# A change to a kernel

A Trainium2 kernel in raw Bass for eight cores. Each change is traced through the code before it is run; then its result is given, and at the end why.

## The inputs

From the reference program:

~~~python
kernel_name = 'mk_seq_preln_d1_jaxref_1024_325dd4'
def setup_inputs(seed: int = 0):
    np.random.seed(seed)
    _w = jnp.asarray
    def _L0_attn_setup():
        import jax, jax.numpy as jnp
        import numpy as np
        DIM = 1024
        HEADS = 16
        GROUPS = 4
        DIM_HEAD = 64
        INNER = HEADS * DIM_HEAD
        KV_DIM = 2 * DIM_HEAD * GROUPS
        B, N = (4, 2048)
        EPS = 1e-06
        def _layernorm(x, scale, bias, eps=EPS):
            mu = jnp.mean(x, axis=-1, keepdims=True)
            var = jnp.mean(jnp.square(x - mu), axis=-1, keepdims=True)
            return (x - mu) * jax.lax.rsqrt(var + eps) * scale + bias
        key = jax.random.key(seed)
        ks = jax.random.split(key, 10)
        lecun = lambda k, shape: jax.random.normal(k, shape, jnp.float32) * (1.0 / np.sqrt(shape[0]))
        return {'x': jax.random.normal(ks[0], (B, N, DIM), jnp.float32), 'ln_scale': jnp.ones((DIM,), jnp.float32), 'ln_bias': jnp.zeros((DIM,), jnp.float32), 'Wq': lecun(ks[1], (DIM, INNER)), 'Wkv': lecun(ks[2], (DIM, KV_DIM)), 'qn_scale': jnp.ones((DIM_HEAD,), jnp.float32), 'qn_bias': jnp.zeros((DIM_HEAD,), jnp.float32), 'kn_scale': jnp.ones((DIM_HEAD,), jnp.float32), 'kn_bias': jnp.zeros((DIM_HEAD,), jnp.float32), 'Wout': lecun(ks[3], (INNER, DIM))}
    _L0_attn_in = _L0_attn_setup()
    def _L0_ffn_setup():
        import jax, jax.numpy as jnp
        import numpy as np
        EMBED_DIM = 1024
        HIDDEN = 4 * EMBED_DIM
        BATCH, SEQ = (4, 4096)
        EPS = 1e-05
        def _quant_weight(w):
            s = jnp.clip(jnp.mean(jnp.abs(w)), EPS, None)
            wq = jnp.clip(jnp.round(w / s), -1.0, 1.0) * s
            return w + jax.lax.stop_gradient(wq - w)
        def _quant_act(x):
            scale = 127.0 / jnp.clip(jnp.max(jnp.abs(x), axis=-1, keepdims=True), EPS, None)
            xq = jnp.clip(jnp.round(x * scale), -128.0, 127.0) / scale
            return x + jax.lax.stop_gradient(xq - x)
        def _bitlinear(x, w):
            return jnp.einsum('bsi,oi->bso', _quant_act(x), _quant_weight(w))
        key = jax.random.key(seed)
        k1, k2, k3 = jax.random.split(key, 3)
        x = jax.random.normal(k1, (BATCH, SEQ, EMBED_DIM), dtype=jnp.float32)
        w1 = jax.random.normal(k2, (HIDDEN, EMBED_DIM), dtype=jnp.float32) * (1.0 / np.sqrt(EMBED_DIM))
        w2 = jax.random.normal(k3, (EMBED_DIM, HIDDEN), dtype=jnp.float32) * (1.0 / np.sqrt(HIDDEN))
        return {'x': x, 'w1': w1, 'w2': w2}
    _L0_ffn_in = _L0_ffn_setup()
    _d = {
        "L0_attn_x": _L0_attn_in["x"],
        "L0_attn_ln_scale": _L0_attn_in["ln_scale"],
        "L0_attn_ln_bias": _L0_attn_in["ln_bias"],
        "L0_attn_Wq": _L0_attn_in["Wq"],
        "L0_attn_Wkv": _L0_attn_in["Wkv"],
        "L0_attn_qn_scale": _L0_attn_in["qn_scale"],
        "L0_attn_qn_bias": _L0_attn_in["qn_bias"],
        "L0_attn_kn_scale": _L0_attn_in["kn_scale"],
        "L0_attn_kn_bias": _L0_attn_in["kn_bias"],
        "L0_attn_Wout": _L0_attn_in["Wout"],
        "L0_ffn_w1": _L0_ffn_in["w1"],
        "L0_ffn_w2": _L0_ffn_in["w2"],
    }
    _x0 = _d["L0_attn_x"]
    _d["L0_attn_x"] = jax.random.normal(jax.random.fold_in(jax.random.key(seed), 1), (16, 2048, 1024), dtype=_x0.dtype)
    del _x0
    return _d
~~~

## The kernel

This version passes the check below. Parts that the changes do not touch are left out, as marked.

~~~python
import numpy as np
import ml_dtypes
from contextlib import ExitStack
import concourse.bass as bass
import concourse.mybir as mybir
from concourse.bass_utils import run_bass_kernel_spmd
from concourse.alu_op_type import AluOpType as OP
F32 = mybir.dt.float32
BF16 = mybir.dt.bfloat16
F16 = mybir.dt.float16
F8 = mybir.dt.float8e4
I32 = mybir.dt.int32
AF = mybir.ActivationFunctionType
AX = mybir.AxisListType
NSEQ, N, D, NH, NG, DH, HID = 2, 2048, 1024, 16, 4, 64, 4096
NT = NSEQ * N // 128
NB = NSEQ * N // 512
RND = 1536.0
SPLIT = 1.9375 / 0.5
SIGN_AND_TWO = -0x3F3F3F40
TABLES = "natural_log_exp_and_others"
SLOTS = {"SG": 6, "LK": 8, "LX": 4, "LAO": 2, "OUT": 4, "SPL": 4, "HTD": 2}
DMA = ("CONST", "SG", "SH", "LK", "LX", "LAO", "AOS", "OUT", "SPL", "LXT", "WRO", "WRQ", "WQS", "WOS", "YTD", "HTD")
TILES = {1: (0, 3), 2: (3, 7), 3: (7, 11), 4: (11, 15), 5: (15, 19), 6: (19, 23), 7: (23, 27), 8: (27, 32)}
STAGE = {2: 4, 3: 8, 4: 12, 5: 16, 6: 20}
SH_SLOT = (0, 1, 2, 3, 0, 1, 2, 4, 0, 1, 4, 0, 4, 0, 4, 0)
PROLOGUE_BANKS = tuple(range(6))
STEADY_BANKS = (0, 1)
TAIL_BANKS = tuple(range(8))
DIRECT = 27
PE_JOBS = ("XT", "KV", "KT", "Q", "QT", "WO", "F1", "F2", "WS")
SHARED = ("XN", "XTE", "KVE", "QE", "WA")
STARTUP = {
    "pe": """
        XT0.0 XT0.1 XT0.2 XT0.3 KV0 KV+0 KV1 KV+1 KV2 KV3 KV+2 KV+3 XT1.0 XT1.1 XT1.2 XT1.3 Q0.0 Q0.1 Q+0.0
        Q1.0 Q+0.1 Q1.1 Q+1.0 Q+1.1 XT2.0 XT2.1 XT2.2 KV4 XT2.3 KV+4 KV5 KT0 KV+5 KV6 Q2.0 KV+6 Q2.1 Q+2.0
        KV7 Q+2.1 Q3.0 KV+7 Q+3.0 Q3.1 QT0 Q+3.1 XT3.0 XT3.1 QT1 XT3.2 XT3.3 QT2 KV8 KV+8 KV9 KT1 KV10 KV+9
        KV11 KV+10 QT3 KV+11 S S S PV S PV KV12 S KV+12 KV13 S KV+13 KV14 S KV15 KV+14 PV KV+15 KT2 S PV
        XT4.0 PV PV S PV S PV XT4.1 XT4.2 S PV XT4.3 KT3 S PV KV16 KV+16 S PV S PV XT5.0 KV17 S PV XT5.1
        KV+17 S PV S PV XT5.2 S PV XT5.3 S KV18 PV S PV KV+18 KV19 S PV S PV KV+19 S PV S PV XT6.0 XT6.1 S PV
        XT6.2 XT6.3 S PV S PV S PV S PV S PV S PV S PV S PV S PV KV20 S PV S PV KV21 S PV S PV KV+20 S PV S
# ... lines 42 to 62 left out
    "dve": """
        BN0 BN1 BN2 BN3 BND0 NM0 WKC0 BNE0 WKC1 BN4 XTE0.3 BN5 BN6 WQM0 BN7 WQM1 NM1 WQM2 XN5 WQM3 BN8 XTE1.3
        BN9 KRD0 BN10 KRD1 BN11 KRD2 BN12 NM2 KRD3 BN13 XN10 QE1.1 BN14 QRD0 BN15 KVE4 QN0 QRD1 KRD4 NM3 KRD5
        XN15 KVE6 QN1 QE2.0 KRD6 QE2.1 KTE0 QE3.0 QRD2 QTE0 KRD7 QN2 QTE1 XTE3.2 QRD3 QTE2 KVE8 QN3 KRD8 KTE1
        BN16 KRD9 BN17 QTE3 KRD10 BN18 KRD11 BN19 BN20 NM4 BN21 KVE12 BN22 XN18 KRD12 BN23 KRD13 KVE15 KRD14
        KTE2 KRD15 BN24 NM5 BN25 XTE4.2 BN26 KTE3 XN23 XN20 BN27 KRD16 WA1.0 XTE5.1 NM6 KVE17 WA1.1 NRM0 XN25
        XN27 KRD17 KVE18 WA1.5 BN28 KRD18 BN29 XTE6.1 BN30 XTE6.3 BN31 KRD19 WA1.2 NM7 WA1.7 XN30 WA1.4 NRM1
        WA1.3 WA1.6 KVE20 KRD20 WA1.8 KRD21 KVE22 WA1.11 KRD22 WA1.10 KRD23 KTE4 NRM2 WA1.13 XTE7.3 WA1.12
        WA1.9 WA0.1 KVE24 KRD24 KVE25 WA0.2 KRD25 WA1.14 KRD26 WA0.3 NRM3 KTE5 KRD27 WA0.0 WA1.15 WA0.8 KRD28
        WA0.4 KRD29 WA0.5 KTE6 KVE30 WA0.7 NRM4 KRD30 KVE31 WA0.6 KRD31 WA0.9 WSE1 QE4.0 WA0.12 QE4.1 WA0.11
        QRD4 NRM5 QE5.0 QE5.1 QN4 KTE7 QRD5 WA0.14 QN5 QE6.0 WA0.15 QE6.1 WA0.10 QRD6 WA0.13 QE7.0 QE7.1 NRM6
        QN6 QRD7 QTE4 WSE0 QN7 QTE5 WT0.0 QTE6 WT0.1 QTE7
    """,
    "pool": """
        ONES0 XN2 XN1 XN3 KSQ0 KSQ1 WQC0 WQC1 WQC2 WQC3 KSQ2 KSQ3 XN11 QSQ0 KN0 KN1 KN2 KN3 QSQ1 KSQ4 KSQ5
        XN12 XN14 KSQ6 XN13 QSQ2 KSQ7 QSQ3 KN4 KN5 KN6 KN7 KSQ8 KSQ9 KSQ10 KSQ11 KN8 KN9 KN10 KN11 XN16 XN17
        KSQ12 XN19 KSQ13 KSQ14 KSQ15 KN12 KN13 KN14 KN15 XN21 XN22 KSQ16 KSQ17 XN24 XN26 KSQ18 KSQ19 XN28
        XN31 XN29 KN16 KN17 KN18 KN19 KSQ20 KSQ21 KSQ22 KSQ23 KN20 KN21 KN22 KN23 KSQ24 KSQ25 KSQ26 KSQ27
        KN24 KN25 KN26 KN27 KSQ28 KSQ29 KSQ30 KSQ31 KN28 KN29 KN30 KN31 QSQ4 QSQ5 QSQ6 QSQ7
    """,
    "sp": """
        LK0 LK1 LK2 LK3 CONST0 SG0 SG1 LK4 LK5 LK6 LK7 SG2 SG3 SG4 SG5 LK8 LK9 LK10 LK11 LK12 LK13 LK14 LK15
        SPL1 SG6 SG7 SG8 SPL2 SG9 LK16 LK17 LK18 LK19 LK20 LK21 LK22 LK23 SPL3 WOS0 WQS0 LK24 LK25 LK26 LK27
        SG11 SG10 SPL4 SG14 SG15 SG12 LK28 LK29 LK30 LK31 SPL5 SG17 SPL6 SG13 SG16 SH7 SG18 SG21 SG20 SG23
        SG22 SG19 SG27 SPL7 SG28 SG24 SG29 SG26 SG25 SG34 SG30 SG31 SG33 SG32 SG35 LXT1 SH0 SG38 SG37 SG40
        SG36 SG39 SG41 SG48 SG49
    """,
}
def chunk(j):
    return 10 + j if j < 6 else j - 6
class Plan:
    def __init__(self):
        self.order = {e: [] for e in ("pe", "act", "dve", "pool", "sp")}
        self.count = {}
        self.value = {}
        self.bank = {}
        self.before = {}
        self.held = {}
        self.banks = PROLOGUE_BANKS
        self.first = {}
        self.turn = 0
        self.due = []
        self.now = 0
    def put(self, engine, kind, *ix):
        name = kind + (str(ix[-1] % SLOTS[kind]) if kind in SLOTS else
                       str(SH_SLOT[ix[-1]]) if kind == "SH" else "_" + engine if kind in SHARED else "")
        self.count[name] = self.count.get(name, 0) + 1
        self.value[(kind, *ix)] = (name, self.count[name] * (16 if kind in DMA else 1))
        self.order[engine].append((kind, *ix))
        if kind in PE_JOBS:
            k = self.banks[self.turn % len(self.banks)]
            self.turn += 1
            self.bank[(kind, *ix)] = k
            self.before[(kind, *ix)] = self.held.get(k)
            self.held[k] = (kind, *ix)
    def at(self, delay, engine, kind, *ix):
        self.due.append((self.now + delay, engine, kind, *ix))
    def flush(self, until=None):
        left = []
        for k, (when, *job) in enumerate(self.due):
            if until is not None and tuple(until) in self.value:
                left = left + self.due[k:]
                break
            if when <= self.now or until is not None:
                self.put(*job)
            else:
                left.append((when, *job))
        self.due = left
    def need(self, *job):
        if job not in self.value:
            self.flush(until=job)
        assert job in self.value, job
def make_plan():
    pl = Plan()
    put, at = pl.put, pl.at
    def tick():
        pl.now += 1
        pl.flush()
    def gap(cost):
        return (cost, list)
    def q(T, h, k=None):
# ... lines 144 to 146 left out
            put("pe", "Q", T, h)
        if k == 0:
            return
        pl.order["pe"].append(("Q+", T, h))
        put("dve", "QE", T, h)
        if h == 1:
            put("pool", "QSQ", T)
            at(2, "dve", "QRD", T)
            at(3, "act", "RQ", T)
            at(4, "dve", "QN", T)
    def qt(T):
        pl.need("QN", T)
        put("pe", "QT", T)
        put("dve", "QTE", T)
    def lao(T):
        put("sp", "LAO", T)
    def wo(T, h, k):
        if k == 0:
            pl.need("LX", T)
            if T and h == 0:
                pl.need("YQ", T - 1)
            put("pe", "WO", T, h)
            return
        pl.order["pe"].append(("WO+", T, h))
        put("dve", "WOE", T, h)
        if h == 1:
            put("dve", "MV3", T)
            put("dve", "AM3", T)
            at(2, "act", "R3", T)
            at(3, "dve", "YQ", T)
    def ytd(T):
        pl.need("YQ", T)
        put("sp", "YTD", T)
    def f1(T, n, k):
        if k == 0:
            if T and n == 0:
                pl.need("HQ", T - 1, 1)
            put("pe", "F1", T, n)
            return
# ... lines 186 to 200 left out
    def htd(T, h):
        pl.need("HQ", T, h)
        put("sp", "HTD", T, h)
    def htd2(T):
        return [(0.0, htd, T, 0), (0.0, htd, T, 1)]
    def f2(T, h, k):
        if k == 0:
            put("pe", "F2", T, h)
        else:
            pl.order["pe"].append(("F2+", T, h, k))
        if k == 7:
            put("dve", "F2E", T, h)
            if h == 1:
                put("sp", "OUT", T)
                if T + 4 < NT:
                    at(1, "sp", "LX", T + 4)
    def F1(T):
        return [(1.0, f1, T, n, k) for n in range(8) for k in (0, 1)]
    def F2(T):
        return [(1.0, f2, T, h, k) for h in (0, 1) for k in range(8)]
    def Q(T):
        return [(1.0, q, T, h, k) for h in (0, 1) for k in (0, 1)]
    def WO(T):
        return [(1.0, wo, T, h, k) for h in (0, 1) for k in (0, 1)]
# ... lines 225 to 240 left out
    REFILL = [(0, r) for r in range(2, 16)] + [(1, r) for r in range(16)]
# ... lines 242 to 253 left out
            at(3, "sp", "LX", 2)
            at(3, "sp", "LX", 3)
    for engine in pl.order:
        startup(engine)
    stream = 0
    for p in range(1, NB + 1):
        jobs = []
        A = 4 * (p + 1)
        if p == 1:
            put("sp", "LXT", 2)
            jobs += [gap(4.5)] + Q(8) + Q(9) + Q(10) + [(0.6, qt, 8)] + Q(11) + [(0.6, qt, 9)]
            jobs += [(0.0, put, "sp", "WRO", 1), (0.0, put, "sp", "LX", 0), (0.0, put, "sp", "LX", 1)]
            jobs += [gap(3.0), (0.6, qt, 10), gap(4.0), (0.0, lao, 0), (0.0, lao, 1), (0.6, qt, 11), gap(3.0)]
            jobs += WO(0) + [gap(1.0)] + WO(1) + [gap(2.5), (0.0, ytd, 0), gap(2.0)] + F1(0) + [(0.0, ytd, 1), (0.0, lao, 2)]
            jobs += [gap(1.0)] + F1(1) + [gap(2.0)] + WO(2) + htd2(0)
            jobs += [(0.0, lao, 3), gap(4.0)] + F2(0)[:8] + [(0.0, ytd, 2)] + F2(0)[8:] + htd2(1)
            jobs += WO(3) + F1(2) + F2(1)[:8] + [(0.0, ytd, 3)] + F2(1)[8:] + htd2(2)
        elif p < NB:
            for T in range(*TILES[p]):
                new = T == TILES[p][0]
# ... lines 274 to 355 left out
    def __init__(self, q, plan, sems):
        self.q, self.plan, self.sems, self.passed = q, plan, sems, {}
    def wait_ge(self, *job):
        name, value = self.plan.value[job]
        if self.passed.get(name, 0) < value:
            self.q.wait_ge(self.sems[name], value)
            self.passed[name] = value
def build_program(detect_races=True):
# ... lines 364 to 367 left out
    x_in = nc.dram_tensor("x", [NSEQ * N, D], F32, kind="ExternalInput").ap()
    wq_in = nc.dram_tensor("wq", [D, D], F32, kind="ExternalInput").ap()
    wkv_in = nc.dram_tensor("wkv", [D, 512], F32, kind="ExternalInput").ap()
    wout_in = nc.dram_tensor("wout", [D, D], F32, kind="ExternalInput").ap()
    w1t_in = nc.dram_tensor("w1t", [D, HID], F32, kind="ExternalInput").ap()
    w2t_in = nc.dram_tensor("w2t", [HID, D], F32, kind="ExternalInput").ap()
    ln2_in = nc.dram_tensor("ln2", [128, 16], F32, kind="ExternalInput").ap()
    qkn_in = nc.dram_tensor("qkn", [128, 4], F32, kind="ExternalInput").ap()
    qkr_in = nc.dram_tensor("qkr", [128, 256], F32, kind="ExternalInput").ap()
    idb_in = nc.dram_tensor("idb", [128, 128], BF16, kind="ExternalInput").ap()
    ones_in = nc.dram_tensor("ones", [128, 128], F32, kind="ExternalInput").ap()
    y_out = nc.dram_tensor("y", [NSEQ * N, D], F32, kind="ExternalOutput").ap()
    scr_x = nc.dram_tensor("scr_x", [NB, 128, 4096], BF16).ap()
    scr_ao = nc.dram_tensor("scr_ao", [NB, 128, 4096], BF16).ap()
    scr_wq = nc.dram_tensor("scr_wq", [128, 8192], BF16).ap()
    scr_wo = nc.dram_tensor("scr_wo", [128, 8192], BF16).ap()
    def sb(name, width, dt):
        return es.enter_context(nc.sbuf_tensor(name, [128, width], dt))[:]
    W1f = sb("W1", 8 * HID, F8)
    W1 = W1f.rearrange("p (c w) -> p c w", w=HID)
    WOB = W1f.bitcast(BF16)[:, 8192:16384]
    W2f = sb("W2", 32 * D, F8)
    W2 = W2f.rearrange("p (c w) -> p c w", w=D)
    WR = sb("WR", 8192, BF16)
    WRc = WR.rearrange("p (c w) -> p c w", w=D)
    K = sb("K", 2 * 2 * N, BF16).rearrange("p (s g n) -> p s g n", s=2, g=2)
    V = sb("V", 2 * 4 * 16 * 65, BF16).rearrange("p (s g k d) -> p s g k d", s=2, g=4, k=16)
    QB = [sb(f"QB{i}", 4096, BF16) for i in range(2)]
    QBc = [a.rearrange("p (c w) -> p c w", w=512) for a in QB]
    WKV = QBc[1]
    Pf = sb("P", 4 * 1024, BF16)
    P = Pf.rearrange("p (k w) -> p k w", w=1024)
    AOf = sb("AO", 4 * 1024, BF16)
    AO = AOf.rearrange("p (t w) -> p t w", w=1024)
    XS = sb("XS", 2 * 1024, F32).rearrange("p (k w) -> p k w", w=1024)
    XSb = XS.rearrange("p k w -> p (k w)").bitcast(BF16)
    AOT = XSb[:, 2048:4096].rearrange("p (k c w) -> p k c w", k=2, c=8)
    XQ = sb("XQ", 1024, F32)
    X2 = sb("X2", 4 * 1024, F32).rearrange("p (k w) -> p k w", w=1024)
    XC = sb("XC", 1024, F32)
    YB = sb("YB", 1024, F32)
    YQ = YB.bitcast(F16)[:, 0:1024]
    YQB = YB.bitcast(BF16)[:, 0:1024]
    YT = YB.bitcast(BF16)[:, 1024:2048].rearrange("p (c w) -> p c w", w=128)
    KR = YB.rearrange("p (k w) -> p k w", w=256)
    KS = XC.rearrange("p (k w) -> p k w", w=256)
    H = sb("H", HID, F32)
    HQ = sb("HQ", HID, F16)
    XN = HQ.bitcast(BF16).rearrange("p (t w) -> p t w", w=1024)
    HT = sb("HT", HID, BF16)
    HTc = [a.rearrange("p (c w) -> p c w", w=128) for a in (HT, Pf)]
    HQB = HQ.bitcast(BF16)
    XT = [a.rearrange("p (c w) -> p c w", w=512) for a in (QB[0], HT, Pf, HT, XSb, HT, XSb, HT)]
    SG = [W2f.bitcast(F32)[:, 2048 * k:2048 * k + 2048] for k in range(4)] + \
        [H[:, 2048 * k:2048 * k + 2048] for k in range(2)]
    SH = [HT.bitcast(F32), SG[3], SG[2], SG[1], X2[:, 2:4].rearrange("p k w -> p (k w)")]
    XK8 = [X2[:, k] for k in range(4)] + [W1f.bitcast(F32)[:, 1024 * k:1024 * k + 1024] for k in range(4)]
    XK = [XK8[T % (8 if T < 28 else 4)] for T in range(NT)]
    QH = sb("QH", 2 * 1024, BF16).rearrange("p (k w) -> p k w", w=1024)
    KH = XC.bitcast(BF16)[:, 1024:2048].rearrange("p (t w) -> p t w", w=256)
    idb = sb("c_idb", 128, BF16)
    ones = sb("c_ones", 128, F32)
# ... lines 430 to 433 left out
    def col(name, width):
        cols[name] = sb("s_" + name, width, F32)
        return cols[name]
# ... lines 437 to 453 left out
    rq = col("rq", 32)
# ... lines 455 to 461 left out
    PSf = es.enter_context(nc.psum_tensor("PS", [128, 2 * 1024], F32))[:]
    PS = PSf.rearrange("p (k w) -> p k w", w=1024)
    PV = es.enter_context(nc.psum_tensor("PV", [128, 1024], F32))[:]
    PA = es.enter_context(nc.psum_tensor("PA", [128, 1024], F32))[:]
    PVr = PV.rearrange("p (r w) -> p r w", w=512)
    def bank(dt, *job):
        k = pl.bank[job]
        area, k = (PA, k) if k < 2 else (PSf, k - 2) if k < 6 else (PV, k - 6)
        return area[:, 512 * k:512 * k + 512] if dt == F32 else \
            area.bitcast(dt)[:, 1024 * k:1024 * k + 1024]
    CONSUMER = {"S": "EXP", "PV": "NRM", "XT": "XTE", "KV": "KVE", "KT": "KTE", "Q": "QE", "QT": "QTE", "WO": "WOE",
                "F1": "F1E", "F2": "F2E", "WS": "WSE"}
    def consumer(kind, *ix):
        if kind == "F1" and ix[0] >= DIRECT:
            return ("GP", *ix)
        return (CONSUMER[kind], *ix)
    sems = {name: es.enter_context(nc.semaphore("m_" + name)) for name in pl.count}
    vseq = es.enter_context(nc.semaphore("vseq"))
    aseq = es.enter_context(nc.semaphore("aseq"))
    blk = es.enter_context(nc.Block())
    def stages(T):
        return max([2] + [p + 1 for p in STAGE if STAGE[p] + 2 <= T])
    def normed(engine, first, last):
        for T in range(first, last):
            engine.wait_ge("XN", T)
    def turned(engine, b):
        for j in range(4):
            engine.wait_ge("XTE", b, j)
    def emptied(engine, b):
        if b == 3:
            engine.wait_ge("SPL", 1)
            engine.wait_ge("KV", 7)
        elif b == 4:
            engine.wait_ge("QN", 3)
        elif b > 4:
            engine.wait_ge("SPL", b - 2)
            engine.wait_ge("KV", 4 * b - 5)
    def taken(engine, T):
        if T >= 2:
            engine.wait_ge("QN", T - 2)
        if T >= 4:
            engine.wait_ge("SPL", 6)
            engine.wait_ge("KV", 27)
    @blk.sync
    def _(q):
        sp = Queue(q, pl, sems)
        for kind, *ix in pl.order["sp"]:
# ... lines 509 to 512 left out
            elif kind == "SG":
# ... lines 514 to 521 left out
                elif 16 <= i < 42:
                    m, r = 1 - (i - 16) // 16, (i - 16) % 16
                    sp.wait_ge("WA", m, r)
                elif i >= 48:
                    sp.wait_ge("WT", 0, i - 48)
                if i < 2:
                    q.dma_start(out=slot.rearrange("p (c w) -> p c w", w=512),
                                in_=wkv_in[512 * i:512 * i + 512].rearrange("(c p) w -> p c w", p=128)
                                ).then_inc(sems[f"SG{i % 6}"], 16)
                elif i < 26:
                    w_in, r = (wq_in, i - 2) if i < 6 else (wout_in, i - 6) if i < 10 else (w2t_in, i - 10)
                    q.dma_start(out=slot.rearrange("p (c w) -> p c w", w=1024),
                                in_=w_in[256 * r:256 * r + 256].rearrange("(c p) w -> p c w", p=128)
                                ).then_inc(sems[f"SG{i % 6}"], 16)
                else:
                    r = i - 26 if i < 42 else chunk(i - 42)
                    q.dma_start(out=slot, in_=w1t_in[128 * (r // 2):128 * (r // 2) + 128,
                                                     2048 * (r % 2):2048 * (r % 2) + 2048]
                                ).then_inc(sems[f"SG{i % 6}"], 16)
            elif kind == "SH":
                r, = ix
# ... lines 543 to 545 left out
                elif r == 0:
                    sp.wait_ge("SPL", 7)
                    sp.wait_ge("KV", 31)
                elif r < 4:
# ... lines 550 to 555 left out
            elif kind == "LK":
                T, = ix
                if T >= 8:
                    sp.wait_ge("XN", T - (8 if T < 28 else 4))
                q.dma_start(out=XK[T], in_=x_in[128 * T:128 * T + 128]).then_inc(sems[f"LK{T % 8}"], 16)
            elif kind == "LX":
                T, = ix
                if T >= 4:
                    sp.wait_ge("OUT", T - 4)
                else:
                    normed(sp, 28, 32)
                    if T >= 2:
                        sp.wait_ge("WT", 1, 14)
                q.dma_start(out=X2[:, T % 4], in_=x_in[128 * T:128 * T + 128]).then_inc(sems[f"LX{T % 4}"], 16)
            elif kind == "AOS":
                p, = ix
                sp.wait_ge("NRM", 8 * p + 7)
                q.dma_start(out=scr_ao[p], in_=AOf).then_inc(sems["AOS"], 16)
            elif kind == "LAO":
                T, = ix
                sp.wait_ge("AOS", T // 4)
                sp.wait_ge("QN", 4 * stages(T) + 3)
                if T >= 2:
                    sp.wait_ge("WO", T - 2, 1)
                q.dma_start_transpose(out=AOT[:, T % 2], in_=scr_ao[T // 4, :, 1024 * (T % 4):1024 * (T % 4) + 1024]
                                      ).then_inc(sems[f"LAO{T % 2}"], 16)
            elif kind == "YTD":
                T, = ix
                sp.wait_ge("YQ", T)
                if T >= 1:
                    sp.wait_ge("F1", T - 1, 7)
                q.dma_start_transpose(out=YT, in_=YQB).then_inc(sems["YTD"], 16)
            elif kind == "HTD":
# ... lines 589 to 598 left out
                q.dma_start_transpose(out=HTc[T >= DIRECT and T % 2][:, 16 * h:16 * h + 16],
                                      in_=HQB[:, 2048 * h:2048 * h + 2048]).then_inc(sems[f"HTD{h}"], 16)
            elif kind == "SPL":
                b, = ix
                turned(sp, b)
                q.dma_start(out=scr_x[b], in_=(None, HT, Pf, HT, XSb, HT, XSb, HT)[b]).then_inc(sems[f"SPL{b % 4}"], 16)
            elif kind == "LXT":
                b, = ix
                sp.wait_ge("SPL", b)
                if b == 1:
                    sp.wait_ge("KV", 31)
                else:
                    sp.wait_ge("S", 128 * (b - 1) - 1)
                q.dma_start(out=QB[b % 2], in_=scr_x[b]).then_inc(sems["LXT"], 16)
            elif kind == "WQS":
                sp.wait_ge("WQC", 3)
                q.dma_start(out=scr_wq, in_=WR).then_inc(sems["WQS"], 16)
            elif kind == "WOS":
                sp.wait_ge("WOC", 3)
                q.dma_start(out=scr_wo, in_=WOB).then_inc(sems["WOS"], 16)
            elif kind == "WRO":
                p, = ix
                sp.wait_ge("WOS", 0)
# ... lines 622 to 628 left out
            elif kind == "OUT":
                T, = ix
                sp.wait_ge("F2E", T, 1)
                q.dma_start(out=y_out[128 * T:128 * T + 128], in_=X2[:, T % 4]).then_inc(sems[f"OUT{T % 4}"], 16)
        for T in range(NT - 4, NT):
            sp.wait_ge("OUT", T)
    @blk.tensor
    def _(q):
        pe = Queue(q, pl, sems)
        def free(kind, *ix):
            was = pl.before[(kind, *ix)]
            if was is not None:
                pe.wait_ge(*consumer(*was))
        q.wait_ge(sems["CONST"], 80)
        for kind, *ix in pl.order["pe"]:
# ... lines 644 to 659 left out
                ins.then_inc(sems["S"], 1)
            elif kind == "PV":
# ... lines 662 to 665 left out
                pe.wait_ge("EXP", i)
                pe.wait_ge("KVE", 16 * s + kt)
                pe.wait_ge("ONES", 0)
                if kt == 0 and u:
# ... lines 670 to 677 left out
            elif kind == "XT":
# ... lines 679 to 682 left out
                for c in (0, 1):
                    for t in range(4):
                        ins = q.transpose(out=o[:, 512 * c + 128 * t:512 * c + 128 * t + 128],
                                          in_=XN[:, t, 256 * j + 128 * c:256 * j + 128 * c + 128], identity=idb)
                ins.then_inc(sems["XT"], 1)
            elif kind in ("KV", "KV+"):
                T, = ix
# ... lines 690 to 712 left out
            elif kind in ("Q", "Q+"):
# ... lines 714 to 716 left out
                if first:
                    free("Q", T, h)
                    if p == 0:
                        turned(pe, 0)
                    else:
                        pe.wait_ge("LXT", p)
                    if p < 3:
                        pe.wait_ge("WQC", 3)
                    else:
                        pe.wait_ge("WRQ", p - 1)
                o = bank(F32, "Q", T, h)
                for c in range(4) if first else range(4, 8):
                    ins = q.matmul(out=o, lhsT=QBc[p % 2][:, c, 128 * t:128 * t + 128],
                                   rhs=WRc[:, c, 512 * h:512 * h + 512], start=(c == 0), stop=(c == 7))
                if not first:
                    ins.then_inc(sems["Q"], 1)
            elif kind == "QT":
                T, = ix
                free("QT", T)
                pe.wait_ge("QN", T)
                o = bank(BF16, "QT", T)
                for c in range(8):
                    ins = q.transpose(out=o[:, 128 * c:128 * c + 128], in_=QH[:, T % 2, 128 * c:128 * c + 128],
                                      identity=idb)
                ins.then_inc(sems["QT"], 1)
            elif kind in ("WO", "WO+"):
                T, h = ix
                first = kind == "WO"
                if first:
                    free("WO", T, h)
                    pe.wait_ge("LAO", T)
                    pe.wait_ge("WRO", stages(T) - 1)
                o = bank(F32, "WO", T, h)
# ... lines 750 to 767 left out
            elif kind in ("F2", "F2+"):
                T, h, k = (*ix, 0) if kind == "F2" else ix
                if k == 0:
                    free("F2", T, h)
                    pe.wait_ge("HTD", T, 0)
                    pe.wait_ge("WT", 1, 15)
                if k == 4:
                    pe.wait_ge("HTD", T, 1)
                o = bank(F32, "F2", T, h)
                for c in range(4 * k, 4 * k + 4):
# ... lines 778 to 781 left out
            elif kind == "WS":
                m, = ix
                free("WS", m)
                for r in range(16):
                    pe.wait_ge("WA", m, r)
                o = bank(F32, "WS", m)
                q.matmul(out=o[:, 0:16], lhsT=ones, rhs=wsum[:, 16 * m:16 * m + 16],
                         start=True, stop=True).then_inc(sems["WS"], 1)
    @blk.scalar
    def _(q):
        act = Queue(q, pl, sems)
        seq = [0]
        def then(ins):
            ins.then_inc(aseq, 1)
            seq[0] += 1
            q.wait_ge(aseq, seq[0])
        table = [None]
        def use(name):
            if table[0] != name:
                q.preload_act_table_set(name)
                table[0] = name
        use(TABLES)
        act.wait_ge("ONES", 0)
        for kind, *ix in pl.order["act"]:
            if kind == "EXP":
# ... lines 807 to 810 left out
                act.wait_ge("BNE", 0)
                act.wait_ge("SPL", 2)
                act.wait_ge("KV", 11)
                q.activation(out=P[:, i % 4], in_=PS[:, i % 2], func=AF.Exp, bias=nbnd[:, 0:1],
                             scale=0.125).then_inc(sems["EXP"], 1)
            elif kind == "GEL":
                T, h = ix
                if h == 0:
                    use("gelu_and_others")
                    act.wait_ge("F1E", T, 7)
                half = H[:, 2048 * h:2048 * h + 2048]
                q.activation(out=half, in_=half, func=AF.Gelu).then_inc(sems["GEL"], 1)
                if h == 1:
                    use(TABLES)
            elif kind == "GP":
                T, n = ix
                use("gelu_and_others")
                act.wait_ge("F1", T, n)
                act.wait_ge("YQ", T)
                act.wait_ge("HQ", T - 1, n // 4)
                q.activation(out=H[:, 512 * n:512 * n + 512], in_=bank(F32, "F1", T, n), func=AF.Gelu,
# ... lines 832 to 844 left out
            elif kind == "XN":
                T, = ix
                b, t = divmod(T, 4)
                act.wait_ge("NM", b)
                if b:
                    act.wait_ge("XT", b - 1, 3)
                q.activation(out=XN[:, t], in_=XK[T], func=AF.Identity, bias=nmx[:, T:T + 1],
                             scale=rx[:, T:T + 1]).then_inc(sems["XN_act"], 1)
            elif kind == "XTE":
                b, j = ix
                act.wait_ge("XT", b, j)
                emptied(act, b)
                o = bank(BF16, "XT", b, j)
# ... lines 858 to 863 left out
            elif kind == "KVE":
                T, = ix
# ... lines 866 to 887 left out
            elif kind == "RQ":
                T, = ix
                act.wait_ge("QRD", T)
                o = rq[:, 16 * (T % 2):16 * (T % 2) + 16]
                then(q.activation(out=o, in_=ssq[:, 16 * (T % 2):16 * (T % 2) + 16], func=AF.Ln,
                                  bias=cst[:, 1:2], scale=1.0 / 64))
                q.activation(out=o, in_=o, func=AF.Exp, scale=-0.5).then_inc(sems["RQ"], 1)
            elif kind == "R3":
                T, = ix
# ... lines 897 to 899 left out
                then(q.activation(out=o, in_=mv3[:, 2 * T + 1:2 * T + 2], func=AF.Ln, bias=cst[:, 2:3]))
                q.activation(out=o, in_=o, func=AF.Exp, scale=-0.5).then_inc(sems["R3"], 1)
            elif kind == "WOC":
                i, = ix
                act.wait_ge("SG", 6 + i)
                q.activation(out=WOB[:, 2048 * i:2048 * i + 2048], in_=SG[i],
                             func=AF.Copy).then_inc(sems["WOC"], 1)
            elif kind == "WA":
                m, r = ix
                act.wait_ge("SG", 26 - 16 * m + r)
                act.wait_ge("ONES", 0)
                w = SG[(26 - 16 * m + r) % 6]
# ... lines 912 to 914 left out
    def _(q):
        pool = Queue(q, pl, sems)
        for kind, *ix in pl.order["pool"]:
            if kind == "ONES":
                q.memset(wsum, 0.0)
                for k, v in enumerate((1e-11, 1e-6, 1e-5)):
                    q.memset(cst[:, k:k + 1], v)
                q.memset(V.rearrange("p s g k d -> p (s g k) d")[:, :, 64:65], 1.0).then_inc(sems["ONES"], 1)
            elif kind == "WQC":
                i, = ix
                pool.wait_ge("WQM", i)
                q.tensor_tensor(out=WR[:, 2048 * i:2048 * i + 2048].rearrange("p (g d) -> p g d", d=64),
                                in0=SG[2 + i].rearrange("p (g d) -> p g d", d=64),
                                in1=gmean[:, 32 * i:32 * i + 32].unsqueeze(2).broadcast_to([128, 32, 64]),
                                op=OP.subtract).then_inc(sems["WQC"], 1)
            elif kind == "KSQ":
                T, = ix
                pool.wait_ge("KVE", T)
                if T >= 2:
                    pool.wait_ge("KRD", T - 2)
                q.tensor_tensor(out=KS[:, T % 2], in0=KR[:, T % 4], in1=KR[:, T % 4],
                                op=OP.mult).then_inc(sems["KSQ"], 1)
            elif kind == "KN":
                T, = ix
                b, t = divmod(T, 4)
                pool.wait_ge("RK", b)
                pool.wait_ge("KVE", T)
                if t == 0 and b:
                    pool.wait_ge("KT", b - 1)
                k = b % 2 * 16 + 4 * t
                q.tensor_tensor(out=KH[:, t].rearrange("p (g d) -> p g d", d=64),
                                in0=KR[:, T % 4].rearrange("p (g d) -> p g d", d=64),
                                in1=rk[:, k:k + 4].unsqueeze(2).broadcast_to([128, 4, 64]),
                                op=OP.mult).then_inc(sems["KN"], 1)
            elif kind == "XN":
                T, = ix
                b, t = divmod(T, 4)
                pool.wait_ge("NM", b)
                if b:
                    pool.wait_ge("XT", b - 1, 3)
                q.tensor_scalar(out=XN[:, t], in0=XK[T], scalar1=rx[:, T:T + 1], scalar2=nmx[:, T:T + 1],
                                op0=OP.mult, op1=OP.add).then_inc(sems["XN_pool"], 1)
            elif kind == "QSQ":
                T, = ix
                for h in (0, 1):
                    pool.wait_ge("QE", T, h)
                if T >= 1:
                    pool.wait_ge("QRD", T - 1)
                q.tensor_tensor(out=XQ, in0=XS[:, T % 2], in1=XS[:, T % 2],
                                op=OP.mult).then_inc(sems["QSQ"], 1)
    @blk.vector
    def _(q):
        dve = Queue(q, pl, sems)
        seq = [0]
        def then(ins):
            ins.then_inc(vseq, 1)
            seq[0] += 1
            q.wait_ge(vseq, seq[0])
        for kind, *ix in pl.order["dve"]:
            if kind == "NRM":
# ... lines 975 to 1011 left out
            elif kind == "BN":
                T, = ix
                dve.wait_ge("LK", T)
                if T >= 2:
                    dve.wait_ge("BN", T - 2)
# ... lines 1017 to 1026 left out
            elif kind == "XN":
                T, = ix
# ... lines 1029 to 1031 left out
                if b:
                    dve.wait_ge("XT", b - 1, 3)
                q.tensor_scalar(out=XN[:, t], in0=XK[T], scalar1=mvx[:, 2 * T:2 * T + 1],
                                scalar2=rx[:, T:T + 1], op0=OP.subtract, op1=OP.mult).then_inc(sems["XN_dve"], 1)
            elif kind == "XTE":
                b, j = ix
                dve.wait_ge("XT", b, j)
                emptied(dve, b)
                o = bank(BF16, "XT", b, j)
# ... lines 1041 to 1046 left out
            elif kind == "KVE":
                T, = ix
# ... lines 1049 to 1056 left out
            elif kind == "KRD":
                T, = ix
# ... lines 1059 to 1077 left out
                              in_=bank(F32, "Q", T, h)).then_inc(sems["QE_dve"], 1)
            elif kind == "QRD":
                T, = ix
# ... lines 1081 to 1083 left out
                                axis=AX.X, op=OP.add).then_inc(sems["QRD"], 1)
            elif kind == "QN":
                T, = ix
                dve.wait_ge("RQ", T)
                if T >= 2:
                    dve.wait_ge("QT", T - 2)
                q.tensor_tensor(out=QH[:, T % 2].rearrange("p (g d) -> p g d", d=64),
                                in0=XS[:, T % 2].rearrange("p (g d) -> p g d", d=64),
                                in1=rq[:, 16 * (T % 2):16 * (T % 2) + 16].unsqueeze(2).broadcast_to([128, 16, 64]),
                                op=OP.mult).then_inc(sems["QN"], 1)
            elif kind == "QTE":
                T, = ix
                p, t = divmod(T, 4)
                dve.wait_ge("QT", T)
                if p == 0 and t == 0:
                    dve.wait_ge("KV", 3)
                q.tensor_scalar(out=QBc[p % 2][:, :, 128 * t:128 * t + 128],
                                in0=bank(BF16, "QT", T).rearrange("p (c w) -> p c w", w=128),
                                scalar1=qkn[:, 0:1], scalar2=qkn[:, 1:2], op0=OP.mult,
                                op1=OP.add).then_inc(sems["QTE"], 1)
            elif kind == "WOE":
                T, h = ix
                dve.wait_ge("WO", T, h)
                dve.wait_ge("LX", T)
                q.tensor_tensor(out=X2[:, T % 4, 512 * h:512 * h + 512], in0=bank(F32, "WO", T, h),
                                in1=X2[:, T % 4, 512 * h:512 * h + 512], op=OP.add).then_inc(sems["WOE"], 1)
            elif kind == "MV3":
                T, = ix
                dve.wait_ge("WOE", T, 1)
                if T >= 1:
                    dve.wait_ge("YQ", T - 1)
                q.bn_stats(out=bs3[:, 0:6], in_=X2[:, T % 4, 0:512])
                then(q.bn_stats(out=bs3[:, 6:12], in_=X2[:, T % 4, 512:1024]))
                q.bn_aggr(out=mv3[:, 2 * T:2 * T + 2], in_=bs3).then_inc(sems["MV3"], 1)
            elif kind == "AM3":
                T, = ix
# ... lines 1120 to 1124 left out
            elif kind == "YQ":
                T, = ix
                dve.wait_ge("R3", T)
                dve.wait_ge("AM3", T)
                dve.wait_ge("WSE", 0)
# ... lines 1130 to 1139 left out
                then(q.tensor_scalar(out=YQ, in0=XC, scalar1=tmp[:, 2:3], scalar2=RND, op0=OP.mult, op1=OP.add))
                q.tensor_scalar(out=YQB, in0=YQ, scalar1=-RND, scalar2=None, op0=OP.add).then_inc(sems["YQ"], 1)
            elif kind == "F1E":
                T, n = ix
                dve.wait_ge("F1", T, n)
                dve.wait_ge("YQ", T)
                if T >= 1:
                    dve.wait_ge("HQ", T - 1, n // 4)
                dve.wait_ge("WT", 0, 11)
                q.tensor_scalar(out=H[:, 512 * n:512 * n + 512], in0=bank(F32, "F1", T, n), scalar1=c1[:, T:T + 1],
                                scalar2=None, op0=OP.mult).then_inc(sems["F1E"], 1)
            elif kind == "HX":
                T, n = ix
# ... lines 1153 to 1162 left out
            elif kind == "HQ":
# ... lines 1164 to 1171 left out
                        dve.wait_ge("HM", T, 1)
                    dve.wait_ge("WSE", 1)
                    then(q.tensor_scalar(out=a, in0=a, scalar1=tmp[:, 5:6], scalar2=1e-5, op0=OP.max, op1=OP.max))
                    q.tensor_scalar(out=c2[:, T:T + 1], in0=a, scalar1=wred[:, 18:19], scalar2=None, op0=OP.mult)
                    then(q.reciprocal(out=tmp[:, 6:7], in_=a))
                    then(q.tensor_scalar(out=tmp[:, 7:8], in0=tmp[:, 6:7], scalar1=127.0, scalar2=None, op0=OP.mult))
                if T >= 1:
                    dve.wait_ge("HTD", T - 1, h)
                else:
                    dve.wait_ge("XT", 7, 3)
                then(q.tensor_scalar(out=HQ[:, 2048 * h:2048 * h + 2048], in0=H[:, 2048 * h:2048 * h + 2048],
                                     scalar1=tmp[:, 7:8], scalar2=RND, op0=OP.mult, op1=OP.add))
                q.tensor_scalar(out=HQB[:, 2048 * h:2048 * h + 2048], in0=HQ[:, 2048 * h:2048 * h + 2048],
                                scalar1=-RND, scalar2=None, op0=OP.add).then_inc(sems["HQ"], 1)
            elif kind == "F2E":
                T, h = ix
                dve.wait_ge("F2", T, h)
                dve.wait_ge("HQ", T, 0)
                q.scalar_tensor_tensor(out=X2[:, T % 4, 512 * h:512 * h + 512], in0=bank(F32, "F2", T, h),
                                       scalar=c2[:, T:T + 1], in1=X2[:, T % 4, 512 * h:512 * h + 512],
                                       op0=OP.mult, op1=OP.add).then_inc(sems["F2E"], 1)
            elif kind == "WKC":
                i, = ix
                dve.wait_ge("SG", i)
                if i:
                    dve.wait_ge("WKC", i - 1)
# ... lines 1198 to 1210 left out
            elif kind == "WQM":
                i, = ix
                dve.wait_ge("SG", 2 + i)
                m = gmean[:, 32 * i:32 * i + 32]
                then(q.tensor_reduce(out=m, in_=SG[2 + i].rearrange("p (g d) -> p g d", d=64), axis=AX.X, op=OP.add))
# ... lines 1216 to 1227 left out
            elif kind == "WA":
                m, r = ix
                dve.wait_ge("SG", 26 - 16 * m + r)
                dve.wait_ge("ONES", 0)
                q.tensor_reduce(out=wsum[:, 16 * m + r:16 * m + r + 1], in_=SG[(26 - 16 * m + r) % 6], axis=AX.X,
                                op=OP.add, apply_absolute_value=True).then_inc(sems["WA_dve"], 1)
            elif kind == "WT":
                m, r = ix
                dve.wait_ge("WSE", m)
                if m == 0:
                    if r >= 6:
                        dve.wait_ge("SG", 42 + r)
                    dve.wait_ge("WOS", 0)
                    normed(dve, 12, 24)
# ... lines 1242 to 1256 left out
def head_order():
    out = []
    for c in range(8):
        a = c if c < 4 else c + 4
        out += list(range(64 * a, 64 * a + 64)) + list(range(64 * a + 256, 64 * a + 320))
    return np.array(out)
def make_inmaps(L):
# ... lines 1264 to 1267 left out
    shared = dict(
# ... lines 1269 to 1276 left out
        qkn=np.ascontiguousarray(np.stack([np.tile(a, 2) for a in norms], axis=1)),
        qkr=np.ascontiguousarray(np.tile(np.concatenate(norms)[None], (128, 1))),
# ... lines 1279 to 1287 left out
def kernel(**inputs):
    nc = build_program()
    maps = make_inmaps(inputs)
    res = run_bass_kernel_spmd(nc, maps, core_ids=list(range(8)))
    out = np.empty((16, N, D), dtype=np.float32)
    for core in range(8):
        out[2 * core:2 * core + 2] = res.results[core]["y"].reshape(NSEQ, N, D)
    return out
~~~

## The check

Each version is built for the chip and then run in the instruction-level simulator with its race detector on. The run must end, and the outputs must be finite and agree with the reference within bounds. A version can fail by a data race, a semaphore race, a deadlock, NaN or inf, wrong values, a read of memory that it has not written, or a refusal by the build. The simulator fills memory that was never written with NaN and refuses most reads of bytes that still belong to an earlier tile. The race detector takes semaphore waits and drains, with what follows from them, as order. Queue order serves between TensorE's matmuls and transposes, except in the row-tile case below; on another engine it does not order a compute instruction's write after an earlier compute instruction's read, whatever the distance. It also counts as data races, when nothing orders them, two engines on one PSUM bank and 32-partition quadrant, reads included; two matmuls from different row tiles of one tiling mode into one bank and quadrant; and two Pool instructions in which different Q7 cores both read or both write the same 16 partitions, the cores being counted from each operand's start partition. A wait on an engine's compute instruction covers its earlier compute instructions. Most reads of SBUF or PSUM bytes last written under another tensor's name are refused, padding included.

## Change 1, to the kernel above

~~~diff
--- before.py
+++ after.py
@@ -19,7 +19,7 @@
 SPLIT = 1.9375 / 0.5
 SIGN_AND_TWO = -0x3F3F3F40
 TABLES = "natural_log_exp_and_others"
-SLOTS = {"SG": 6, "LK": 8, "LX": 4, "LAO": 2, "OUT": 4, "SPL": 4, "HTD": 2}
+SLOTS = {"SG": 6, "LK": 8, "LX": 4, "LAO": 2, "OUT": 4, "SPL": 4, "HTD": 2, "LXT": 2}
 DMA = ("CONST", "SG", "SH", "LK", "LX", "LAO", "AOS", "OUT", "SPL", "LXT", "WRO", "WRQ", "WQS", "WOS", "YTD", "HTD")
 TILES = {1: (0, 3), 2: (3, 7), 3: (7, 11), 4: (11, 15), 5: (15, 19), 6: (19, 23), 7: (23, 27), 8: (27, 32)}
 STAGE = {2: 4, 3: 8, 4: 12, 5: 16, 6: 20}
@@ -29,7 +29,7 @@
 TAIL_BANKS = tuple(range(8))
 DIRECT = 27
 PE_JOBS = ("XT", "KV", "KT", "Q", "QT", "WO", "F1", "F2", "WS")
-SHARED = ("XN", "XTE", "KVE", "QE", "WA")
+SHARED = ("XN", "XTE", "KVE", "QE", "QN", "WA")
 STARTUP = {
     "pe": """
         XT0.0 XT0.1 XT0.2 XT0.3 KV0 KV+0 KV1 KV+1 KV2 KV3 KV+2 KV+3 XT1.0 XT1.1 XT1.2 XT1.3 Q0.0 Q0.1 Q+0.0
@@ -70,22 +70,22 @@
         WA1.3 WA1.6 KVE20 KRD20 WA1.8 KRD21 KVE22 WA1.11 KRD22 WA1.10 KRD23 KTE4 NRM2 WA1.13 XTE7.3 WA1.12
         WA1.9 WA0.1 KVE24 KRD24 KVE25 WA0.2 KRD25 WA1.14 KRD26 WA0.3 NRM3 KTE5 KRD27 WA0.0 WA1.15 WA0.8 KRD28
         WA0.4 KRD29 WA0.5 KTE6 KVE30 WA0.7 NRM4 KRD30 KVE31 WA0.6 KRD31 WA0.9 WSE1 QE4.0 WA0.12 QE4.1 WA0.11
-        QRD4 NRM5 QE5.0 QE5.1 QN4 KTE7 QRD5 WA0.14 QN5 QE6.0 WA0.15 QE6.1 WA0.10 QRD6 WA0.13 QE7.0 QE7.1 NRM6
-        QN6 QRD7 QTE4 WSE0 QN7 QTE5 WT0.0 QTE6 WT0.1 QTE7
+        QRD4 NRM5 QE5.0 QE5.1 KTE7 QRD5 WA0.14 QE6.0 WA0.15 QE6.1 WA0.10 QRD6 WA0.13 QE7.0 QE7.1 NRM6
+        QRD7 QTE4 WSE0 QTE5 WT0.0 QTE6 WT0.1 QTE7
     """,
     "pool": """
         ONES0 XN2 XN1 XN3 KSQ0 KSQ1 WQC0 WQC1 WQC2 WQC3 KSQ2 KSQ3 XN11 QSQ0 KN0 KN1 KN2 KN3 QSQ1 KSQ4 KSQ5
         XN12 XN14 KSQ6 XN13 QSQ2 KSQ7 QSQ3 KN4 KN5 KN6 KN7 KSQ8 KSQ9 KSQ10 KSQ11 KN8 KN9 KN10 KN11 XN16 XN17
         KSQ12 XN19 KSQ13 KSQ14 KSQ15 KN12 KN13 KN14 KN15 XN21 XN22 KSQ16 KSQ17 XN24 XN26 KSQ18 KSQ19 XN28
         XN31 XN29 KN16 KN17 KN18 KN19 KSQ20 KSQ21 KSQ22 KSQ23 KN20 KN21 KN22 KN23 KSQ24 KSQ25 KSQ26 KSQ27
-        KN24 KN25 KN26 KN27 KSQ28 KSQ29 KSQ30 KSQ31 KN28 KN29 KN30 KN31 QSQ4 QSQ5 QSQ6 QSQ7
+        KN24 KN25 KN26 KN27 KSQ28 KSQ29 KSQ30 KSQ31 KN28 KN29 KN30 KN31 QSQ4 QSQ5 QN4 QSQ6 QN5 QSQ7 QN6 QN7
     """,
     "sp": """
         LK0 LK1 LK2 LK3 CONST0 SG0 SG1 LK4 LK5 LK6 LK7 SG2 SG3 SG4 SG5 LK8 LK9 LK10 LK11 LK12 LK13 LK14 LK15
         SPL1 SG6 SG7 SG8 SPL2 SG9 LK16 LK17 LK18 LK19 LK20 LK21 LK22 LK23 SPL3 WOS0 WQS0 LK24 LK25 LK26 LK27
         SG11 SG10 SPL4 SG14 SG15 SG12 LK28 LK29 LK30 LK31 SPL5 SG17 SPL6 SG13 SG16 SH7 SG18 SG21 SG20 SG23
         SG22 SG19 SG27 SPL7 SG28 SG24 SG29 SG26 SG25 SG34 SG30 SG31 SG33 SG32 SG35 LXT1 SH0 SG38 SG37 SG40
-        SG36 SG39 SG41 SG48 SG49
+        SG36 SG39 SG41 LXT2 SG48 SG49
     """,
 }
 def chunk(j):
@@ -153,7 +153,7 @@
             put("pool", "QSQ", T)
             at(2, "dve", "QRD", T)
             at(3, "act", "RQ", T)
-            at(4, "dve", "QN", T)
+            at(4, "pool" if T < 12 else "dve", "QN", T)
     def qt(T):
         pl.need("QN", T)
         put("pe", "QT", T)
@@ -172,8 +172,8 @@
         if h == 1:
             put("dve", "MV3", T)
             put("dve", "AM3", T)
-            at(2, "act", "R3", T)
-            at(3, "dve", "YQ", T)
+            at(2 + (T < 32), "act", "R3", T)
+            at(3 + (T < 32), "dve", "YQ", T)
     def ytd(T):
         pl.need("YQ", T)
         put("sp", "YTD", T)
@@ -260,7 +260,6 @@
         jobs = []
         A = 4 * (p + 1)
         if p == 1:
-            put("sp", "LXT", 2)
             jobs += [gap(4.5)] + Q(8) + Q(9) + Q(10) + [(0.6, qt, 8)] + Q(11) + [(0.6, qt, 9)]
             jobs += [(0.0, put, "sp", "WRO", 1), (0.0, put, "sp", "LX", 0), (0.0, put, "sp", "LX", 1)]
             jobs += [gap(3.0), (0.6, qt, 10), gap(4.0), (0.0, lao, 0), (0.0, lao, 1), (0.6, qt, 11), gap(3.0)]
@@ -417,6 +416,7 @@
     HT = sb("HT", HID, BF16)
     HTc = [a.rearrange("p (c w) -> p c w", w=128) for a in (HT, Pf)]
     HQB = HQ.bitcast(BF16)
+    HQt = HQB.rearrange("p (c w) -> p c w", w=512)
     XT = [a.rearrange("p (c w) -> p c w", w=512) for a in (QB[0], HT, Pf, HT, XSb, HT, XSb, HT)]
     SG = [W2f.bitcast(F32)[:, 2048 * k:2048 * k + 2048] for k in range(4)] + \
         [H[:, 2048 * k:2048 * k + 2048] for k in range(2)]
@@ -607,9 +607,11 @@
                 sp.wait_ge("SPL", b)
                 if b == 1:
                     sp.wait_ge("KV", 31)
+                elif b == 2:
+                    sp.wait_ge("XT", 7, 3)
                 else:
                     sp.wait_ge("S", 128 * (b - 1) - 1)
-                q.dma_start(out=QB[b % 2], in_=scr_x[b]).then_inc(sems["LXT"], 16)
+                q.dma_start(out=HQB if b == 2 else QB[b % 2], in_=scr_x[b]).then_inc(sems[f"LXT{b % 2}"], 16)
             elif kind == "WQS":
                 sp.wait_ge("WQC", 3)
                 q.dma_start(out=scr_wq, in_=WR).then_inc(sems["WQS"], 16)
@@ -725,8 +727,9 @@
                     else:
                         pe.wait_ge("WRQ", p - 1)
                 o = bank(F32, "Q", T, h)
+                turn = HQt if p == 2 else QBc[p % 2]
                 for c in range(4) if first else range(4, 8):
-                    ins = q.matmul(out=o, lhsT=QBc[p % 2][:, c, 128 * t:128 * t + 128],
+                    ins = q.matmul(out=o, lhsT=turn[:, c, 128 * t:128 * t + 128],
                                    rhs=WRc[:, c, 512 * h:512 * h + 512], start=(c == 0), stop=(c == 7))
                 if not first:
                     ins.then_inc(sems["Q"], 1)
@@ -817,7 +820,7 @@
                 T, h = ix
                 if h == 0:
                     use("gelu_and_others")
-                    act.wait_ge("F1E", T, 7)
+                act.wait_ge("F1E", T, 4 * h + 3)
                 half = H[:, 2048 * h:2048 * h + 2048]
                 q.activation(out=half, in_=half, func=AF.Gelu).then_inc(sems["GEL"], 1)
                 if h == 1:
@@ -962,6 +965,15 @@
                     pool.wait_ge("QRD", T - 1)
                 q.tensor_tensor(out=XQ, in0=XS[:, T % 2], in1=XS[:, T % 2],
                                 op=OP.mult).then_inc(sems["QSQ"], 1)
+            elif kind == "QN":
+                T, = ix
+                pool.wait_ge("RQ", T)
+                if T >= 2:
+                    pool.wait_ge("QT", T - 2)
+                q.tensor_tensor(out=QH[:, T % 2].rearrange("p (g d) -> p g d", d=64),
+                                in0=XS[:, T % 2].rearrange("p (g d) -> p g d", d=64),
+                                in1=rq[:, 16 * (T % 2):16 * (T % 2) + 16].unsqueeze(2).broadcast_to([128, 16, 64]),
+                                op=OP.mult).then_inc(sems["QN_pool"], 1)
     @blk.vector
     def _(q):
         dve = Queue(q, pl, sems)
@@ -1090,13 +1102,15 @@
                 q.tensor_tensor(out=QH[:, T % 2].rearrange("p (g d) -> p g d", d=64),
                                 in0=XS[:, T % 2].rearrange("p (g d) -> p g d", d=64),
                                 in1=rq[:, 16 * (T % 2):16 * (T % 2) + 16].unsqueeze(2).broadcast_to([128, 16, 64]),
-                                op=OP.mult).then_inc(sems["QN"], 1)
+                                op=OP.mult).then_inc(sems["QN_dve"], 1)
             elif kind == "QTE":
                 T, = ix
                 p, t = divmod(T, 4)
                 dve.wait_ge("QT", T)
                 if p == 0 and t == 0:
                     dve.wait_ge("KV", 3)
+                elif p == 2 and t == 0:
+                    dve.wait_ge("S", 127)
                 q.tensor_scalar(out=QBc[p % 2][:, :, 128 * t:128 * t + 128],
                                 in0=bank(BF16, "QT", T).rearrange("p (c w) -> p c w", w=128),
                                 scalar1=qkn[:, 0:1], scalar2=qkn[:, 1:2], op0=OP.mult,
@@ -1178,7 +1192,7 @@
                 if T >= 1:
                     dve.wait_ge("HTD", T - 1, h)
                 else:
-                    dve.wait_ge("XT", 7, 3)
+                    dve.wait_ge("Q", 11, 1)
                 then(q.tensor_scalar(out=HQ[:, 2048 * h:2048 * h + 2048], in0=H[:, 2048 * h:2048 * h + 2048],
                                      scalar1=tmp[:, 7:8], scalar2=RND, op0=OP.mult, op1=OP.add))
                 q.tensor_scalar(out=HQB[:, 2048 * h:2048 * h + 2048], in0=HQ[:, 2048 * h:2048 * h + 2048],
~~~

### Trace

**Step 1. The diff, hunk by hunk.**
- `SLOTS` gains `"LXT": 2`: semaphore `LXT` becomes `LXT0` and `LXT1`.
- `SHARED` gains `QN`: `QN` becomes `QN_dve` and `QN_pool`.
- Startup lists: QN4 to QN7 move from dve to pool; LXT2 enters sp between SG41 and SG48.
- `q()`: QN goes to pool for T < 12.
- `wo()`: R3 and YQ are delayed by one more tick.
- Phase 1: `put("sp", "LXT", 2)` goes.
- `HQt`, a [128, 8, 512] bf16 view of `HQ`.
- SP LXT: b = 2 waits for XT 7.3 and writes `HQB`; increments `LXT{b % 2}`.
- PE Q: p = 2 reads `HQt`.
- ACT GEL: each half waits for F1E 4h+3.
- Pool: new QN branch. DVE: `QN_dve`; QTE 8 waits for S 127; HQ 0 waits for Q 11.1.

**Step 2. LXT semaphores.** LXT1 counts on `LXT1` to 16, LXT2 on `LXT0` to 16, LXT3 on `LXT1` to 32, LXT4 on `LXT0` to 32. The increment `sems[f"LXT{b % 2}"]` agrees with `put`. Could LXT2 and LXT1 fill each other's count while both are in flight? They no longer share a semaphore. LXT4 waits for S 383, whose block-2 queries need Q 8 to 11, and those waited for LXT2; so LXT2 has landed before LXT4 starts. LXT1 and LXT3 stand likewise through S 255. The names do not collide with `LX0` to `LX3`.

**Step 3. LXT2 into HQ.** Its bytes were XN, read by the XT transposes. `sp.wait_ge("XT", 7, 3)` covers the last of them, and XN 28 to 31 precede XT 7. Size: `HQB` holds 4096 bf16, `scr_x[2]` is [128, 4096], and 8 x 512 = 4096. The tensor name stays `HQ`. The DRAM source is covered by the SPL 2 wait. Could SPL6, on the same semaphore, satisfy the value 16? EXP waits for SPL 2. In the PE startup list, PV jobs, each behind an EXP, stand before KV19, and `emptied` for b = 6 waits for KV 19 before XTE 6, which SPL6 needs. SPL2 landed before SPL6 was issued.

**Step 4. Readers and next writer of HQ.** Q 8.0 waits for `LXT` 2 (`LXT0` >= 16), then Q 8 to 11 read `turn[:, c, 128 * t:...]` for t = 0 to 3, columns 0 to 511 of each of eight chunks. The next writer is HQ 0, h = 0 or 1, with `dve.wait_ge("Q", 11, 1)`. Q increments once per (T, h) at its second half, in the order put, and Q(11) stands before WO(0) and F1(0) in phase 1, so the wait cannot be circular. HQ at T = 1 waits for HTD 0, later still. The dropped XT 7.3 wait is implied by Q 11 through LXT2.

**Step 5. QB[0] without LXT2.** Earlier, the load's S 127 wait protected block 0's queries. Now QTE 8 is the first writer, columns 0 to 127 of all chunks, after `dve.wait_ge("S", 127)`. LXT3's formula gives 255 for the end of block 1, so 127 ends block 0. QTE 9 to 11 follow on the same queue behind that wait. Can S 127 come after QTE 8 in a cycle? In the old program Q 8 on PE waited for LXT2, which waited for S 127; hence S 127 stands before Q 8 on PE, and QT 8 follows Q 8. It closes. LXT4 later waits for S 383.

**Step 6. SP queue head.** LXT2 now blocks SG48. XT 7.3 feeds XTE7.3, which dve runs before many WA jobs and before WT0.0, the event SG48 needs. XT 7 needs no SG48. No cycle.

**Step 7. Pool QN data.** It waits for RQ T and QT T-2. RQ waits for QRD; QRD's waits are left out, but it sums what QSQ writes, and QSQ waits for both QE halves. XS is therefore ready. QH: for T = 4, QT 2 waited for the dve's QN 2; at the return, QN 12 on dve waits for QT 10, which waited for the pool's QN 10. Both engine changes are ordered. The operands are SBUF, a legal place for GpSimd, and all start at partition 0, so each Q7 core keeps its own partitions.

**Step 8. What the dve's QN used to order.** QRD T+2 overwrites the `ssq` half that RQ T read. The old QN on dve waited for RQ T. Is that lost? QE T+2 waits for QN T by `taken`, QN T waits for RQ T, QSQ T+2 waits for QE T+2, and QRD T+2 comes after QSQ T+2. The order survives. RQ T+2 overwriting `rq` is behind the same chain. LAO 0 writes AOT, which is XS[1]: it waits for QN 11, now `QN_pool`, the last reader of XS[1].

**Step 9. Pool order in startup.** QSQ4, QSQ5, QN4, QSQ6, QN5, QSQ7, QN6, QN7. QE6 on dve waits for QN4: QN4 needs RQ4, and QSQ5 needs QRD4 and QE5, all earlier on dve. QE7 needs QN5, behind QSQ6, which needs QE6 and QRD5. QRD7 needs QSQ7, which needs QE7 and QRD6. QN6 needs RQ6 and QT4; QT4 needs QN4. QN7 needs QT5. No cycle. The startup ACT order is left out, but RQ needs only QRD.

**Step 10. Pool order in phase 1.** QSQ 8 is put at once and QN 8 is due four ticks later. QSQ 10 comes eight Q jobs after QSQ 8. The earlier program already needed QN 8 ahead of QE 10.0 on dve, six jobs on, so QN 8 also precedes QSQ 10. QSQ 9 may stand on either side without harm.

**Step 11. R3 and YQ one tick later.** MV3 T+1 waits for YQ T. Could it be queued ahead of it? `wo` calls `need("YQ", T - 1)` before WO T, h = 0, which flushes R3 and then YQ. `ytd` calls `need("YQ", T)` as well. R3 stays ahead of YQ in the due list. The f1 body is partly left out.

**Step 12. GEL halves.** Half 0 covers columns 0 to 2047, n = 0 to 3, so F1E T.3 is sufficient; half 1 waits for F1E T.7. F1E T.0 to T.3 each waited for HQ T-1.0, so the old half has been read. The places of both GEL jobs come from left-out lines that the diff does not alter, so table switching keeps its bracket around them.

**Step 13. Weighing.** No fault follows from the printed lines. The riskiest new access is LXT2 into `HQ`, closed by `sp.wait_ge("XT", 7, 3)` in front and `dve.wait_ge("Q", 11, 1)` behind; next is QTE 8 into QB[0], closed by `dve.wait_ge("S", 127)`. What remains is the left-out lines that may have leaned on the dve's QN. The forecast is a pass.

Verdict before the run: it passes the check (chance of passing: 87 in 100).

### Result

The version passed the check.

## Why change 1 passed

A near version failed with a semaphore race:

~~~text
SemaphoreRace: SP (I-210) increments semaphore 166:m_LXT from 16 to 32 and is not ordered after PE (I-2515)'s wait for it >= 16, which can be met by SP (I-197) (incremented it to 16) and also by this update: on hardware the wait may pass after either.
~~~

From that version to this one:

~~~diff
--- before.py
+++ after.py
@@ -20,5 +20,5 @@
 SIGN_AND_TWO = -0x3F3F3F40
 TABLES = "natural_log_exp_and_others"
-SLOTS = {"SG": 6, "LK": 8, "LX": 4, "LAO": 2, "OUT": 4, "SPL": 4, "HTD": 2}
+SLOTS = {"SG": 6, "LK": 8, "LX": 4, "LAO": 2, "OUT": 4, "SPL": 4, "HTD": 2, "LXT": 2}
 DMA = ("CONST", "SG", "SH", "LK", "LX", "LAO", "AOS", "OUT", "SPL", "LXT", "WRO", "WRQ", "WQS", "WOS", "YTD", "HTD")
 TILES = {1: (0, 3), 2: (3, 7), 3: (7, 11), 4: (11, 15), 5: (15, 19), 6: (19, 23), 7: (23, 27), 8: (27, 32)}
@@ -261,5 +261,5 @@
         A = 4 * (p + 1)
         if p == 1:
-            jobs += [gap(0.5)] + Q(8) + Q(9) + Q(10) + [(0.6, qt, 8)] + Q(11) + [(0.6, qt, 9)]
+            jobs += [gap(4.5)] + Q(8) + Q(9) + Q(10) + [(0.6, qt, 8)] + Q(11) + [(0.6, qt, 9)]
             jobs += [(0.0, put, "sp", "WRO", 1), (0.0, put, "sp", "LX", 0), (0.0, put, "sp", "LX", 1)]
             jobs += [gap(3.0), (0.6, qt, 10), gap(4.0), (0.0, lao, 0), (0.0, lao, 1), (0.6, qt, 11), gap(3.0)]
@@ -612,5 +612,5 @@
                 else:
                     sp.wait_ge("S", 128 * (b - 1) - 1)
-                q.dma_start(out=HQB if b == 2 else QB[b % 2], in_=scr_x[b]).then_inc(sems["LXT"], 16)
+                q.dma_start(out=HQB if b == 2 else QB[b % 2], in_=scr_x[b]).then_inc(sems[f"LXT{b % 2}"], 16)
             elif kind == "WQS":
                 sp.wait_ge("WQC", 3)
~~~

The place that could break most easily is the `LXT` count, because the change weakens what LXT2 waits for. In the kernel before the change, LXT2 waited for S 127. The PE runs that score job only after block 1's query jobs have waited for LXT1, likely so, since the PE list is partly left out. LXT1's wait was therefore over before LXT2 could add anything. Now LXT2 waits only for SPL 2 and `sp.wait_ge("XT", 7, 3)`, and nothing places those after the PE's wait or after LXT1's own increment.

The near version kept one `m_LXT`. Its message names SP's increment from 16 to 32 as not ordered after the PE's wait for at least 16. LXT1 takes that count from 0 to 16, so the increment from 16 to 32 is LXT2's, and the wait for 16 is the Q job's wait for LXT1.

Here `sems[f"LXT{b % 2}"]`, with `"LXT": 2` in `SLOTS`, puts LXT1 and LXT2 on different semaphores. LXT3 is on LXT1's, but waits for S 255. LXT4 is on LXT2's, but waits for S 383; block 2's Q waits precede it. The rule comes from the message and from the DMA page of the Trainium skill: two DMAs in flight on one semaphore let a wait pass early. The gap of 4.5 against 0.5 also differs; its own effect is not run.

The trace in hindsight. Step 2 decided it: "They no longer share a semaphore", with 16 and 32 recounted as right and S 255 and S 383 following from `128 * (b - 1) - 1`. It did not name what S 127 had done for the single semaphore. Step 13 ranks the HQ bytes above the count, though the near version's run shows the count as the sharper risk.

Steps 5, 8, 9 and 12 rest partly on left-out lines: PE order, QE and QRD waits, ACT order and GEL placement. The pass settles those doubts for the simulator: no race or deadlock there. It settles nothing about the chip.

To carry over. When a DMA's start wait is replaced by an earlier one, check whether the old wait also kept its increment behind a consumer's wait on a shared semaphore, and whether each slot's next increment is still behind the last wait on it or behind the increments which that wait counts.
